# A change to a kernel

A Trainium2 kernel in raw Bass. Each change is traced through the code before it is run; then its result is given, and at the end why.

## The inputs

From the reference program:

~~~python
kernel_name = 'mk_conv_seq_d2_conv_nchw128_r2_e094ff'
~~~

The reference program's inputs, by name, type and shape:

~~~text
x: float32 [32, 64, 56, 56]
L0_conv_w1: float32 [64, 64, 3, 3]
L0_conv_gamma1: float32 [64]
L0_conv_beta1: float32 [64]
L0_conv_w2: float32 [64, 64, 3, 3]
L0_conv_gamma2: float32 [64]
L0_conv_beta2: float32 [64]
L1_conv_a: float32 [64]
L1_conv_b: float32 [64]
L1_conv_alpha_table: float32 [32, 8]
L1_conv_mix: float32 [64, 8]
L1_conv_id_gain: float32 [64]
L1_conv_bias: float32 [64]
~~~

## The kernel

This version passes the check below. Parts that the changes do not touch are left out, as marked.

~~~python
from contextlib import ExitStack
import concourse.bass as bass
from concourse import mybir
F32 = mybir.dt.float32
F16 = mybir.dt.float16
BF16 = mybir.dt.bfloat16
I32 = mybir.dt.int32
U16 = mybir.dt.uint16
ALU = mybir.AluOpType
ACT = mybir.ActivationFunctionType
AX = mybir.AxisListType
N, C, H, W = 32, 64, 56, 56
P = 2 * C
PAIRS = N // 2
PX = H * W
TAPS = 9
CENTRE = 4
TAP_PARTS = ((CENTRE, 0), *((tap, part) for tap in range(TAPS) if tap != CENTRE for part in range(2)), (CENTRE, 1))
ROWS = 7
TILE = ROWS * W
TILES = 4
BANDS = 2
BAND = H // BANDS
EARLY_TILES = 2
EARLY_ROWS = ((0, 15), (27, 43))
LATE_ROWS = ((15, 27), (43, H))
BAND_PIECES = ((0, 8), (8, 15), (15, BAND))
HB = BAND + 2
COUNTS = 2 * TILES
BANK = 512
EPS = 1e-5
SPLIT = 64.0
K = 32
R = 8
CHUNK = PX // 2
CHUNKS = 2 * PAIRS
SUB = CHUNK // 4
QUADS = 4
TABLES = 5
STEPS = 16
CENTRES = STEPS + 1
ANCHORS = CENTRES // 2 + 1
KNOTS = K + 2
T_NEAR, T_FAR, T_SQ, T_LIN, T_VAL = range(TABLES)
EDGE_QUADS = (0, 1)
MIDDLE_QUADS = (2, 3)
QUAD_ORDER = MIDDLE_QUADS + EDGE_QUADS
QUADS_OF = (QUAD_ORDER, QUAD_ORDER, EDGE_QUADS, EDGE_QUADS, EDGE_QUADS)
GROUP = 32
LIN = 6
AHEAD = 4
SHIFT = 192.0
POINT = 2.0 ** 25
TOP = 33 * POINT - 128
WIDEN = 256.0
GAMMA1, BETA1, GAMMA2, BETA2, SP_A, SP_B, ID_GAIN, BIAS, N_PAR = range(9)
(BN1_S, BN1_B, BN2_S, BN2_B, U_S, U_B, U_FLOOR, U_LO, U_HI, NEG_B2, AMP, INV_AMP, CELL_B,
 MINUS_1, N_CST) = range(15)
BN1_S_HI, BN1_B_HI, VALUE_B = U_LO, U_HI, BN1_S
def wait_past(eng, sem, count):
    if not isinstance(count, int) or count > 0:
        eng.wait_ge(sem, count)
def in_front(eng, value):
    number = value if not hasattr(value, "offset") else value.offset * 4
    if not isinstance(number, int):
        eng.to_reg(number)
    return value
def step_at(q, g):
    return 2 * (4 * (q % 2) + g) + (q in MIDDLE_QUADS)
def convolutions(nc, sem, keep, wts, par_dram, mix_t, alpha_t, x, y1, y2):
    with ExitStack() as ctx:
        def sb(name, shape, dt=F32):
            return ctx.enter_context(nc.sbuf_tensor(name, shape, dt))
# ... lines 74 to 96 left out
        amax = sb("amax", [P, 3])
        inv = sb("inv", [P, 3])
# ... lines 99 to 106 left out
        acc = ctx.enter_context(nc.psum_tensor("acc", [P, 2 * TILES, BANK], F32))
# ... lines 108 to 127 left out
        table_ready = sem("table_ready")
# ... lines 129 to 131 left out
        chain = sem("table_chain")
# ... lines 133 to 150 left out
        def inner(t, first, end):
            return rows(t, first, end)
        def rows(t, first, end):
            return t[:, :].rearrange("p (h w) -> p h w", h=H)[:, first:end, :]
        def pieces(g, conv):
            if isinstance(g, int) and g == 0:
                return [(True, first, end) for first, end in EARLY_ROWS] + [(False, first, end) for first, end in LATE_ROWS]
            return [(False, 0, H)]
        def split_up(g, conv):
            return isinstance(g, int) and g == conv * PAIRS
        def late(g):
            return g + 2
        def lo_late(g, conv):
            return g + 2 if conv == 0 else PAIRS + 1 + 2 * (g - PAIRS + 1)
        def bands(t):
            return t[:, :].rearrange("p (r h w) -> p r h w", r=2, h=HB)
        def band_inner(t):
            return bands(t)[:, :, 1:1 + BAND, :]
        def halo_row(t, band):
            own = slice(band * C, (band + 1) * C)
            row = HB - 1 if band == 0 else 0
            return bands(t)[own, :, row, :]
        def halo_of(t, band):
            return t[band * C:(band + 1) * C, :].rearrange("p (r w) -> p r w", r=2)
        def rounds(eng, conv, body):
            first, last = conv * half_rounds, (conv + 1) * half_rounds - 1
            body(first, first)
            with eng.Fori(first + 1, last) as i:
                body(i, None)
            body(last, last)
        def is_last(n):
            return n in (half_rounds - 1, 2 * half_rounds - 1)
# ... lines 183 to 197 left out
            def halo_rows(t):
                images = t.rearrange("(h c) (r x) -> h c r x", h=BANDS, r=2)
                return images[1][:, :, 0:W], images[0][:, :, CHUNK - W:CHUNK]
            def load(g, b, conv):
                if conv == 0:
                    parts = [(xin[b][:, :], x[g])]
                else:
                    below, above = halo_rows(y1[g - PAIRS])
                    parts = [(xin[b][:, :], y1[g - PAIRS]), (halo_of(halo[b], 0), below), (halo_of(halo[b], 1), above)]
                return [(to, in_front(sp, frm)) for to, frm in parts]
# ... lines 208 to 216 left out
                def load_after(g, b):
                    following = load(g + 2, b, conv)
                    used = in_front(sp, lo_late(g, conv))
                    sp.wait_ge(lo_done, used)
                    for to, frm in following:
                        sp.dma_start(to, frm).then_inc(loaded[b], 16)
                def store(g, b):
                    place = in_front(sp, dst[g - base])
                    done = in_front(sp, 2 * g + 2)
                    sp.wait_ge(evacuated, done)
                    sp.dma_start(place, yout[b][:, :]).then_inc(stored[b], 16)
# ... lines 228 to 247 left out
        def _(pool):
            done = [0]
            def link(ins):
                done[0] += 1
                ins.then_inc(pool_chain, 1)
                pool.wait_ge(pool_chain, done[0])
            link(pool.memset(avg[:, :], 0.0))
            for base in (0, -C, C):
                link(pool.affine_select(out=avg[:, :], in_=avg[:, :], compare_op=ALU.not_equal, fill=0.5,
                                        base=base, pattern=[[-1, P]], channel_multiplier=1))
            pool.memset(tmp[:, 7:8], 0.0).then_inc(averaging_ready, 1)
            link(pool.memset(keep["ident"][:, :], 0.0))
            link(pool.affine_select(out=keep["ident"][:, :], in_=keep["ident"][:, :], compare_op=ALU.not_equal, fill=1.0,
                                    base=0, pattern=[[-1, P]], channel_multiplier=1))
            link(pool.memset(ident4[:, :], 0.0))
            for g in range(4):
                link(pool.affine_select(out=ident4[:, :], in_=ident4[:, :], compare_op=ALU.not_equal, fill=1.0,
                                        base=-g * GROUP, pattern=[[-1, GROUP]], channel_multiplier=1))
            link(pool.memset(cst[:, CELL_B:CELL_B + 1], SHIFT - 0.5 + 2.0 ** -10))
            link(pool.memset(cst[:, MINUS_1:MINUS_1 + 1], -1.0))
            for q in range(QUADS):
                for g in range(4):
                    above = SHIFT + 2 * (step_at(q, g) + 1)
                    link(pool.memset(thr[g * GROUP:(g + 1) * GROUP, q:q + 1],
                                     0.5 - above if q in EDGE_QUADS else above))
                    link(pool.memset(keep["above"][g * GROUP:(g + 1) * GROUP, q:q + 1], above))
            pool.wait_ge(w_loaded[1], 32)
            link(pool.tensor_scalar(below[1][:, :], raw[1][:, :], 0.0, None, ALU.is_lt))
            link(pool.tensor_scalar(signs[1][:, :], raw[1][:, :], 0.0, None, ALU.is_gt))
            link(pool.tensor_tensor(signs[1][:, :], signs[1][:, :], below[1][:, :], ALU.subtract))
            pool.wait_ge(w_chain, 2)
            for part in range(2):
                pool.tensor_scalar(w[1][part][:, :], signs[1][:, :], row_scale[:, part:part + 1],
                                   None, ALU.mult).then_inc(second_weights_ready, 1)
            pool.wait_ge(steps_ready, 1)
            for t in range(TABLES):
                for half in range(2):
                    for q in range(QUADS):
                        for part, d in enumerate((dhi, dlo)):
                            link(pool.tensor_scalar(keep["diag"][part][:, half, t, q, :], ident4[:, :],
                                                    d[:, half, t, q:q + 1], None, ALU.mult))
            keep["diag_ready"] = (pool_chain, done[0])
        def x_bands(b, first, end):
            return xin[b][:, :].rearrange("p (r h w) -> p r h w", r=2, h=BAND)[:, :, first:end]
        def split_bands(b, part, first, end):
            return band_inner(band_split[b][part])[:, :, first:end]
# ... lines 294 to 310 left out
            def normalise(b, i):
                act.wait_ge(loaded[b], 16 * (half_rounds - 1 + b) + 48 * (i - half_rounds + 1))
                act.activation(xin[b][:, :], xin[b][:, :], ACT.Relu, bias=cst[:, BN1_B:BN1_B + 1],
                               scale=cst[:, BN1_S:BN1_S + 1]).then_inc(normed, 1)
# ... lines 315 to 354 left out
                def body(i, n):
                    hi_parts(2 * i + 1, 1, i, conv)
                    evacuate(2 * i, 0, i, conv, conv == 1 and not is_last(n))
                    if not is_last(n):
                        hi_parts(2 * i + 2, 0, i + 1, conv)
                    evacuate(2 * i + 1, 1, i, conv, conv == 1 and not is_last(n))
# ... lines 361 to 371 left out
        def _(dve):
            count = {w_chain: 0, chain: 0, tail: 0}
            def link(ins, of):
                count[of] += 1
                ins.then_inc(of, 1)
                dve.wait_ge(of, count[of])
# ... lines 378 to 386 left out
            def lo_parts(g, b, conv):
# ... lines 388 to 428 left out
                for early, first, end in pieces(g, conv):
# ... lines 430 to 435 left out
                    dve.scalar_tensor_tensor(out=inner(split[b][1], first, end), in0=inner(split[b][0], first, end),
                                             scalar=-SPLIT, in1=rows(xin[b], first, end), op0=ALU.mult,
                                             op1=ALU.add).then_inc(early_lo if early else lo_done, 1)
            def take_last_stats(g, base):
                for t in range(COUNTS):
                    k, r = divmod(t, 2)
                    dve.wait_ge(tile_done, TILES * g + k + 1)
                    dve.bn_stats(stats[:, COUNTS * (g - base) + t, :], acc[:, 2 * k + r, 0:TILE]).then_inc(counted, 1)
            def scaled_parameters():
                link(dve.tensor_scalar(par_hi[:, :], par[:, GAMMA1:BETA1 + 1], 1.0 / SPLIT, None, ALU.mult), chain)
            def most_of_stats(conv):
                dve.wait_ge(counted, (conv * PAIRS + PAIRS - 1) * COUNTS)
                link(dve.bn_aggr(most[:, :], stats[:, 0:(PAIRS - 1) * COUNTS, :]), tail)
                link(dve.tensor_scalar(most_scaled[:, :], most[:, :], 1 - 1 / PAIRS, None, ALU.mult), tail)
                link(dve.tensor_scalar(most_scaled[:, 1:2], most_scaled[:, 1:2], EPS, None, ALU.add), tail)
            def take_stats(g, b, base):
                for t in range(COUNTS):
                    part, r, k = t // 4, t // 2 % 2, t // 4 * 2 + t % 2
                    dve.wait_ge(evacuated, 2 * g + 1 + part)
                    own = slice((r * TILES + k) * TILE, (r * TILES + k + 1) * TILE)
                    dve.bn_stats(stats[:, bass.ds(COUNTS * (g - base) + t, 1), :], yout[b][:, own]).then_inc(counted, 1)
            def copy_table():
                dve.wait_ge(table_ready, 1)
                dve.tensor_copy(ctl[:, :, 2:K + 2],
                                ps_small[:, 0:3 * K].rearrange("p (l k) -> p l k", l=3)).then_inc(table_copied, 1)
            def normalised_tables():
                def col(c):
                    return cst[:, c:c + 1]
                dve.wait_ge(table_copied, 1)
                for to, at in ((0, 2), (1, 2), (K + 2, K + 1), (K + 3, K + 1)):
                    link(dve.tensor_copy(ctl[:, :, to:to + 1], ctl[:, :, at:at + 1]), chain)
                link(dve.tensor_reduce(amax[:, :], ctl[:, :, :], AX.X, ALU.max, apply_absolute_value=True), chain)
                link(dve.tensor_scalar(amax[:, :], amax[:, :], 1e-20, None, ALU.max), chain)
                link(dve.reciprocal(inv[:, :], amax[:, :]), chain)
                link(dve.tensor_scalar(inv[:, :], inv[:, :], WIDEN, None, ALU.mult), chain)
                link(dve.tensor_copy(col(INV_AMP), inv[:, 0:1]), chain)
                link(dve.tensor_scalar(col(AMP), amax[:, 0:1], 1 / WIDEN, None, ALU.mult), chain)
                for l in range(3):
                    link(dve.tensor_scalar(ctl[:, l, :], ctl[:, l, :], inv[:, l:l + 1], None, ALU.mult), chain)
            def coefficients():
                def knots(t, first, count, by):
                    return t[:, :, first:first + by * (count - 1) + 1:by]
                link(dve.memset(bend[:, :, :], 0.0), chain)
                link(dve.tensor_tensor(bend[:, :, 0:KNOTS], ctl[:, :, 0:KNOTS], ctl[:, :, 2:KNOTS + 2], ALU.add), chain)
                link(dve.scalar_tensor_tensor(out=bend[:, :, 0:KNOTS], in0=ctl[:, :, 1:KNOTS + 1], scalar=-2.0,
                                              in1=bend[:, :, 0:KNOTS], op0=ALU.mult, op1=ALU.add), chain)
                for start, first, count in ((0, 0, ANCHORS), (1, 4, ANCHORS - 1)):
                    at = slice(start, CENTRES, 2)
                    before, here, after = (knots(ctl, first + n, count, 4) for n in range(3))
                    value, slope, square = (coef[:, :, t, at] for t in (T_VAL, T_LIN, T_SQ))
                    link(dve.tensor_tensor(value, before, after, ALU.add), chain)
                    link(dve.scalar_tensor_tensor(out=value, in0=here, scalar=4.0, in1=value, op0=ALU.mult,
                                                  op1=ALU.add), chain)
                    link(dve.tensor_tensor(slope, after, before, ALU.subtract), chain)
                    link(dve.tensor_copy(square, knots(bend, first, count, 4)), chain)
                    link(dve.tensor_tensor(coef[:, :, T_NEAR, at], knots(bend, 1 + 2 * start, count, 4),
                                           square, ALU.subtract), chain)
                link(dve.tensor_tensor(coef[:, :, T_FAR, :], knots(bend, 0, CENTRES, 2), knots(bend, 2, CENTRES, 2),
                                       ALU.add), chain)
                link(dve.scalar_tensor_tensor(out=coef[:, :, T_FAR, :], in0=knots(bend, 1, CENTRES, 2), scalar=-2.0,
                                              in1=coef[:, :, T_FAR, :], op0=ALU.mult, op1=ALU.add), chain)
                for t, f in ((T_VAL, 1 / 6), (T_SQ, 1 / 2), (T_LIN, 1 / 2), (T_NEAR, 1 / 6), (T_FAR, 1 / 6)):
                    link(dve.tensor_scalar(coef[:, :, t, :], coef[:, :, t, :], f, None, ALU.mult), chain)
# ... lines 499 to 521 left out
                def col(c):
                    return cst[:, c:c + 1]
# ... lines 524 to 534 left out
            def position_bias():
                def col(c):
                    return cst[:, c:c + 1]
                dve.wait_ge(bn_ready, 2)
                link(dve.scalar_tensor_tensor(out=col(U_B), in0=col(U_S), scalar=col(BN2_B), in1=col(U_FLOOR),
                                              op0=ALU.mult, op1=ALU.add), tail)
# ... lines 541 to 603 left out
            def spline_tables():
                pe.wait_ge(small_loaded, 13 * 16)
                pe.wait_ge(evacuated, 2)
                for l, mix in enumerate((mix_sb[:, :], mix_by_group[:, 0, :], mix_by_group[:, 1, :])):
                    mm = pe.matmul(ps_small[:, l * K:(l + 1) * K], mix, alpha_sb[:, :], start=True, stop=True)
                mm.then_inc(table_ready, 1)
# ... lines 610 to 631 left out
                def begin(k):
                    wait_past(pe, evacuated, 2 * (g - 1) + 1 + (k >= 2))
                    pe.sem_inc(tile_begun, 1)
# ... lines 635 to 683 left out
                def body(i, n):
                    for b in range(2):
                        conv_pair(2 * i + b, b, w[conv], conv)
# ... lines 687 to 693 left out
def spline(nc, sem, keep, y2, x, out):
    with ExitStack() as ctx:
        def sb(name, shape, dt=F32):
            return ctx.enter_context(nc.sbuf_tensor(name, shape, dt))
# ... lines 698 to 705 left out
        offset = [sb(f"offset{b}", [P, CHUNK], I32) for b in range(2)]
        poly = [sb(f"poly{b}", [P, CHUNK]) for b in range(2)]
        far = [sb(f"far{b}", [P, CHUNK]) for b in range(2)]
        far_sq = sb("far_sq", [P, CHUNK])
        dist_sq = sb("dist_sq", [P, CHUNK])
        tab = [ctx.enter_context(nc.psum_tensor(f"tab{s}", [P, 4, BANK], F32)) for s in range(2)]
# ... lines 712 to 729 left out
        lin_ready = sem("lin_ready")
# ... lines 731 to 734 left out
        far_sq_ready = sem("far_sq_ready")
        mask_ready = sem("mask_ready")
        sign_mask_ready = sem("sign_mask_ready")
        table_ready = sem("table_summed")
        table_used = sem("table_used")
        far_part_ready = sem("far_part_ready")
        dist_sq_ready = sem("dist_sq_ready")
        square_ready = sem("square_term_ready")
        edge_block_ready = sem("edge_block_ready")
        slope_ready = sem("slope_and_far_ready")
        terms_added = sem("terms_added")
        whole = sem("chunk_whole")
        block = keep["block"]
        def cc(c):
            return cst[:, c:c + 1]
        def quarters(t):
            return t[:, :].rearrange("p (q x) -> p q x", q=4)
        def summed(c, t):
            return tab[(c + t) % 2][:, :, 0:SUB]
        def mask_of(c, q):
            return edge_mask[c % 2][EDGE_QUADS.index(q)] if q in EDGE_QUADS else middle_mask[MIDDLE_QUADS.index(q)]
        def dve_masks(c):
            return len(QUAD_ORDER) + c * len(MIDDLE_QUADS) if c >= 0 else 0
        def edge_masks(c):
            return max(c, 0) * len(EDGE_QUADS)
        def used(c, t):
            return TABLES * c + t + 1
        def sloped(c):
            return offset[c % 2][:, :].bitcast(F32)
        def image_half(t, c):
            return t[c // 2][:, (c % 2) * CHUNK:(c % 2 + 1) * CHUNK]
        def lin_of(c):
            return lin[c % LIN]
        def copies(c):
            return 256 * (c // 2 + c % 2)
        def half(t, h):
            return t[:, h * 2 * SUB:(h + 1) * 2 * SUB]
        def spread_half(h, s):
            return (cell4[0][:, 2 * s:2 * s + 2, h * 2 * SUB:(h + 1) * 2 * SUB].rearrange("p j (u x) -> p j u x", u=2),
                    tab[s][:, :, 0:SUB].rearrange("p (j u) x -> p j u x", u=2))
        def conv_buffers_free(eng):
            for b in range(2):
                eng.wait_ge(keep["y_stored"][b], 16 * PAIRS)
        @block.sync
        def _(sp):
            def load(c):
                if c < LIN:
                    sp.wait_ge(sum_ready, AHEAD)
                wait_past(sp, stored[c % LIN], 16 * (c // LIN))
                sp.dma_start(lin_of(c)[:, :], image_half(y2, c)).then_inc(y_loaded[c % LIN], 16)
            def spread(c):
                sp.wait_ge(cell_ready, c + 1)
                wait_past(sp, mask_ready, dve_masks(c - 2))
                wait_past(sp, sign_mask_ready, edge_masks(c - 2))
                wait_past(sp, edge_block_ready, c - 2)
                for g in range(4):
                    for j in range(4):
                        sp.dma_start(cell4[c % 2][g * GROUP:(g + 1) * GROUP, j, :],
                                     cell[c % 2][j * GROUP:(j + 1) * GROUP, :]).then_inc(copied[c % 2], 16)
            def store(c):
                sp.wait_ge(whole, c + 1)
                sp.dma_start(image_half(out, c), lin_of(c)[:, :]).then_inc(stored[c % LIN], 16)
            conv_buffers_free(sp)
            spread(1)
            for c in range(CHUNKS):
                if c + 4 < CHUNKS:
                    load(c + 4)
                if c + 2 < CHUNKS:
                    spread(c + 2)
                if c > 0:
                    store(c - 1)
            dst, c = image_half(out, CHUNKS - 1), CHUNKS - 1
            for half in range(2):
                own = slice(half * 2 * SUB, (half + 1) * 2 * SUB)
                sp.wait_ge(whole, CHUNKS + 2 * half + 1)
                sp.dma_start(dst[:, own], lin_of(c)[:, own]).then_inc(stored[c % LIN], 16)
            for b in range(LIN):
                sp.wait_ge(stored[b], 16 * (len(range(b, CHUNKS, LIN)) + (b == c % LIN)))
        @block.gpsimd
        def _(pool):
            def add_x(c):
                pool.wait_ge(scaled, c - AHEAD + 1)
                pool.dma_start(lin_of(c)[:, :], image_half(x, c), accum_op=ALU.add).then_inc(x_added, 16)
            def far_part(c):
                pool.wait_ge(table_used, used(c, T_FAR))
                pool.wait_ge(far_sq_ready, c + 1)
                pool.tensor_tensor(far[c % 2][:, :], far[c % 2][:, :], far_sq[:, :],
                                   ALU.mult).then_inc(far_part_ready, 1)
            def square_term(c):
                pool.wait_ge(table_used, used(c, T_SQ))
                pool.wait_ge(dist_sq_ready, c + 1)
                pool.tensor_tensor(poly[c % 2][:, :], poly[c % 2][:, :], dist_sq[:, :],
                                   ALU.mult).then_inc(square_ready, 1)
            def add_terms(c):
                pool.wait_ge(square_ready, c + 1)
                pool.wait_ge(table_used, used(c, T_VAL))
                pool.tensor_tensor(far[c % 2][:, :], far[c % 2][:, :], poly[c % 2][:, :],
                                   ALU.add).then_inc(terms_added, 1)
            for c in range(CHUNKS):
                if AHEAD <= c + 3 < CHUNKS:
                    add_x(c + 3)
                far_part(c)
                square_term(c)
                if c < CHUNKS - 1:
                    add_terms(c)
        @block.scalar
        def _(act):
            def scale(c):
                act.wait_ge(y_loaded[c % LIN], 16 * (c // LIN + 1))
                act.activation(lin_of(c)[:, :], lin_of(c)[:, :], ACT.Identity, scale=cc(BN2_S)).then_inc(scaled, 1)
            def position(c):
                if c < AHEAD:
                    act.wait_ge(sum_ready, c + 1)
                else:
                    act.wait_ge(x_added, 16 * (c - AHEAD + 1))
                if c >= 2:
                    act.wait_ge(offset_ready, c - 1)
                    act.wait_ge(cell_ready, c - 1)
                act.activation(place[c % 2][:, :], lin_of(c)[:, :], ACT.Identity, bias=cc(U_B),
                               scale=cc(U_S)).then_inc(place_ready, 1)
            def cells(c):
                act.wait_ge(fixed_ready, c + 1)
                if c == 2:
                    act.wait_ge(spread_ready, 4)
                elif c > 2:
                    act.wait_ge(copied[c % 2], copies(c - 2))
                upper = place[c % 2][:, :].bitcast(U16)[:, 1:2 * CHUNK:2]
                act.activation(cell[c % 2][:, :], upper, ACT.Identity, bias=cc(CELL_B),
                               scale=2.0 ** -9).then_inc(cell_ready, 1)
            def position_half(h):
                act.wait_ge(sum_ready if h else sum_half, 1)
                act.activation(half(place[0], h), half(lin_of(0), h), ACT.Identity, bias=cc(U_B),
                               scale=cc(U_S)).then_inc(place_ready if h else place_half, 1)
            def cells_half(h):
                act.wait_ge(fixed_ready if h else fixed_half, 1)
                upper = place[0][:, :].bitcast(U16)[:, h * 4 * SUB + 1:(h + 1) * 4 * SUB:2]
                act.activation(half(cell[0], h), upper, ACT.Identity, bias=cc(CELL_B),
                               scale=2.0 ** -9).then_inc(cell_ready if h else cell_half, 1)
            def take_spread(h, s):
                act.wait_ge(spread_ready, 2 * h + s + 1)
                to, frm = spread_half(h, s)
                act.activation(to, frm, ACT.Copy).then_inc(taken_by_act, 1)
            def distance(c):
                act.wait_ge(offset_ready, c + 1)
                wait_past(act, terms_added, c - 1)
                act.activation(poly[c % 2][:, :], offset[c % 2][:, :], ACT.Abs, scale=1 / POINT).then_inc(dist_ready, 1)
            def far_distance(c):
                act.wait_ge(dist_ready, c + 1)
                wait_past(act, whole, c - 1)
                act.activation(far[c % 2][:, :], poly[c % 2][:, :], ACT.Relu, bias=cc(MINUS_1)).then_inc(far_ready, 1)
            def far_square(c):
                act.wait_ge(far_ready, c + 1)
                wait_past(act, far_part_ready, c)
                act.activation(far_sq[:, :], far[c % 2][:, :], ACT.Square).then_inc(far_sq_ready, 1)
            def distance_square(c):
                act.wait_ge(offset_ready, c + 1)
                wait_past(act, square_ready, c)
                act.activation(dist_sq[:, :], offset[c % 2][:, :], ACT.Square, scale=1 / POINT).then_inc(dist_sq_ready, 1)
            def edge(c, q):
                act.wait_ge(copied[c % 2], copies(c))
                wait_past(act, table_ready, TABLES * (c - 1))
                blocks = slice(0, 3 if q == EDGE_QUADS[0] else 4)
                act.activation(mask_of(c, q)[:, blocks, :], cell4[c % 2][:, blocks, :], ACT.Sign,
                               bias=thr[:, q:q + 1]).then_inc(sign_mask_ready, 1)
# ... lines 899 to 932 left out
        def _(dve):
            def total(c):
                dve.wait_ge(y_loaded[c], 16)
                dve.wait_ge(x_loaded[c], 16)
                y_in, x_in = keep["opening"](c)
                dve.scalar_tensor_tensor(out=lin[c][:, :], in0=y_in[:, :], scalar=cc(BN2_S), in1=x_in[:, :],
                                         op0=ALU.mult, op1=ALU.add).then_inc(sum_ready, 1)
            def total_half(h):
                dve.wait_ge(y_loaded[0], 16)
                dve.wait_ge(x_loaded[0], 16)
                y_in, x_in = keep["opening"](0)
                dve.scalar_tensor_tensor(out=half(lin[0], h), in0=half(y_in, h), scalar=cc(BN2_S), in1=half(x_in, h),
                                         op0=ALU.mult, op1=ALU.add).then_inc(sum_ready if h else sum_half, 1)
            def fixed_half_chunk(h):
                dve.wait_ge(place_ready if h else place_half, 1)
                dve.tensor_scalar(half(place[0], h).bitcast(I32), half(place[0], h), cc(U_LO), cc(U_HI), ALU.max,
                                  ALU.min).then_inc(fixed_ready if h else fixed_half, 1)
            def take_spread(h, s):
                dve.wait_ge(spread_ready, 2 * h + s + 1)
                to, frm = spread_half(h, s)
                dve.tensor_copy(to, frm).then_inc(taken_by_dve, 1)
            def value_constants():
                dve.tensor_scalar(cc(NEG_B2), cc(BN2_B), -1.0, None, ALU.mult).then_inc(constants, 1)
                dve.scalar_tensor_tensor(out=cc(VALUE_B), in0=par[:, ID_GAIN:ID_GAIN + 1], scalar=cc(BN2_B),
                                         in1=par[:, BIAS:BIAS + 1], op0=ALU.mult, op1=ALU.add).then_inc(constants, 1)
                dve.wait_ge(constants, 2)
                for name in ("first", "plain"):
                    base = keep[name][:, T_VAL:T_VAL + 1]
                    dve.scalar_tensor_tensor(out=base, in0=cc(VALUE_B), scalar=cc(INV_AMP), in1=base, op0=ALU.mult,
                                             op1=ALU.add).then_inc(constants, 1)
                dve.wait_ge(constants, 4)
            def linear(c):
                dve.wait_ge(place_ready, c + 1)
                dve.tensor_scalar(lin_of(c)[:, :], lin_of(c)[:, :], cc(NEG_B2),
                                  par[:, ID_GAIN:ID_GAIN + 1], ALU.max, ALU.mult).then_inc(lin_ready, 1)
            def fixed(c):
                dve.wait_ge(place_ready, c + 1)
                dve.tensor_scalar(place[c % 2][:, :].bitcast(I32), place[c % 2][:, :], cc(U_LO), cc(U_HI), ALU.max,
                                  ALU.min).then_inc(fixed_ready, 1)
            def offsets(c):
                dve.wait_ge(fixed_ready, c + 1)
                wait_past(dve, slope_ready, c - 1)
                wait_past(dve, dist_sq_ready, c - 1)
                dve.tensor_scalar(offset[c % 2][:, :], place[c % 2][:, :].bitcast(I32), 5, 5,
                                  ALU.logical_shift_left, ALU.arith_shift_right).then_inc(offset_ready, 1)
            def middle(c, q):
                dve.wait_ge(copied[c % 2], copies(c))
                dve.wait_ge(table_ready, used(c - 1, T_FAR))
                dve.tensor_scalar(mask_of(c, q)[:, :, :], cell4[c % 2][:, :, :], thr[:, q:q + 1], None,
                                  ALU.is_ge).then_inc(mask_ready, 1)
            def edge_block(c):
                dve.wait_ge(copied[c % 2], copies(c))
                wait_past(dve, table_ready, TABLES * (c - 1))
                q = EDGE_QUADS[0]
                dve.tensor_scalar(mask_of(c, q)[:, 3, :], cell4[c % 2][:, 3, :], keep["above"][:, q:q + 1], 2.0,
                                  ALU.is_ge, ALU.mult).then_inc(edge_block_ready, 1)
            def first_masks(h, quads):
                dve.wait_ge(taken_by_act, 2 * h + 1)
                dve.wait_ge(taken_by_dve, 1)
                own = slice(h * 2 * SUB, (h + 1) * 2 * SUB)
                for q in quads:
                    dve.tensor_scalar(mask_of(0, q)[:, :, own], cell4[0][:, :, own], keep["above"][:, q:q + 1],
                                      2.0 if q in EDGE_QUADS else 1.0, ALU.is_ge,
                                      ALU.mult).then_inc(mask_ready if h else mask_half, 1)
            def base(c, t):
                return (keep["plain"] if c == 0 else first)[:, t:t + 1]
            def near_cube(c):
                dve.wait_ge(far_ready, c + 1)
                dve.wait_ge(table_ready, used(c, T_NEAR))
                dve.scalar_tensor_tensor(out=quarters(poly[c % 2]), in0=summed(c, T_NEAR), scalar=base(c, T_NEAR),
                                         in1=quarters(poly[c % 2]), op0=ALU.add, op1=ALU.mult).then_inc(table_used, 1)
            def far_cube(c):
                dve.wait_ge(far_sq_ready, c + 1)
                dve.wait_ge(table_ready, used(c, T_FAR))
                dve.scalar_tensor_tensor(out=quarters(far[c % 2]), in0=summed(c, T_FAR), scalar=base(c, T_FAR),
                                         in1=quarters(far[c % 2]), op0=ALU.add, op1=ALU.mult).then_inc(table_used, 1)
            def square(c):
                dve.wait_ge(table_used, used(c, T_NEAR))
                dve.wait_ge(table_ready, used(c, T_SQ))
                dve.scalar_tensor_tensor(out=quarters(poly[c % 2]), in0=summed(c, T_SQ), scalar=base(c, T_SQ),
                                         in1=quarters(poly[c % 2]), op0=ALU.add,
                                         op1=ALU.add).then_inc(table_used, 1)
            def slope(c):
                dve.wait_ge(dist_ready, c + 1)
                dve.wait_ge(dist_sq_ready, c + 1)
                dve.wait_ge(table_ready, used(c, T_LIN))
                dve.scalar_tensor_tensor(out=quarters(sloped(c)), in0=summed(c, T_LIN), scalar=base(c, T_LIN),
                                         in1=quarters(offset[c % 2]), op0=ALU.add, op1=ALU.mult).then_inc(table_used, 1)
            def slope_and_far(c):
                dve.wait_ge(table_used, used(c, T_LIN))
                dve.wait_ge(far_part_ready, c + 1)
                dve.scalar_tensor_tensor(out=far[c % 2][:, :], in0=sloped(c), scalar=1 / POINT,
                                         in1=far[c % 2][:, :], op0=ALU.mult, op1=ALU.add).then_inc(slope_ready, 1)
            def value(c):
                dve.wait_ge(slope_ready, c + 1)
                dve.wait_ge(table_ready, used(c, T_VAL))
                dve.scalar_tensor_tensor(out=quarters(far[c % 2]), in0=summed(c, T_VAL), scalar=base(c, T_VAL),
                                         in1=quarters(far[c % 2]), op0=ALU.add, op1=ALU.add).then_inc(table_used, 1)
            def finish(c):
                dve.wait_ge(terms_added, c + 1)
                dve.wait_ge(lin_ready, c + 1)
                dve.scalar_tensor_tensor(out=lin_of(c)[:, :], in0=far[c % 2][:, :], scalar=cc(AMP),
                                         in1=lin_of(c)[:, :], op0=ALU.mult, op1=ALU.add).then_inc(whole, 1)
            def last_terms():
                c = CHUNKS - 1
                dve.wait_ge(slope_ready, CHUNKS)
                dve.wait_ge(square_ready, CHUNKS)
                dve.tensor_tensor(poly[c % 2][:, :], poly[c % 2][:, :], far[c % 2][:, :],
                                  ALU.add).then_inc(terms_added, 1)
            def closing_quarters():
                c = CHUNKS - 1
                dve.wait_ge(terms_added, CHUNKS)
                dve.wait_ge(lin_ready, CHUNKS)
                for sub in range(4):
                    own = slice(sub * SUB, (sub + 1) * SUB)
                    dve.wait_ge(table_ready, used(c, T_VAL) + sub)
                    dve.scalar_tensor_tensor(out=poly[c % 2][:, own], in0=summed(c, T_VAL)[:, sub, :],
                                             scalar=base(c, T_VAL), in1=poly[c % 2][:, own], op0=ALU.add,
                                             op1=ALU.add).then_inc(table_used, 1)
                    dve.wait_ge(table_used, used(c, T_VAL) + sub)
                    dve.scalar_tensor_tensor(out=lin_of(c)[:, own], in0=poly[c % 2][:, own], scalar=cc(AMP),
                                             in1=lin_of(c)[:, own], op0=ALU.mult, op1=ALU.add).then_inc(whole, 1)
            for h in range(2):
                total_half(h)
            for h in range(2):
                fixed_half_chunk(h)
            total(1)
# ... lines 1060 to 1064 left out
            first_masks(1, QUAD_ORDER)
            value_constants()
            total(2)
            near_cube(0)
            fixed(2)
            total(3)
            far_cube(0)
            linear(0)
            edge_block(1)
            middle(1, MIDDLE_QUADS[0])
            square(0)
            offsets(1)
            slope(0)
            middle(1, MIDDLE_QUADS[1])
            slope_and_far(0)
            value(0)
            linear(1)
            linear(2)
            for c in range(1, CHUNKS):
                if c > 1:
                    value(c - 1)
                if c + 2 < CHUNKS:
                    fixed(c + 2)
                    linear(c + 2)
                near_cube(c)
                finish(c - 1)
                if c + 1 < CHUNKS:
                    edge_block(c + 1)
                far_cube(c)
                if c + 1 < CHUNKS:
                    middle(c + 1, MIDDLE_QUADS[0])
                square(c)
                if c + 1 < CHUNKS:
                    offsets(c + 1)
                slope(c)
                if c + 1 < CHUNKS:
                    middle(c + 1, MIDDLE_QUADS[1])
                slope_and_far(c)
            last_terms()
            closing_quarters()
        @block.tensor
        def _(pe):
            def product(c, t, q, sub):
                for part in range(2):
                    for j in range(4):
                        mm = pe.matmul(tab[(c + t) % 2][j * GROUP:(j + 1) * GROUP, sub, 0:SUB],
                                       keep["diag"][part][:, j % 2, t, q, :],
                                       mask_of(c, q)[:, j, sub * SUB:(sub + 1) * SUB],
                                       start=(q == QUADS_OF[t][0] and part == 0),
                                       stop=(q == QUADS_OF[t][-1] and part == 1))
                return mm
            def spread_cells(h, s):
                pe.wait_ge(cell_ready if h else cell_half, 1)
                if h:
                    pe.wait_ge(taken_by_dve if s else taken_by_act, 1)
                ones = keep["ident"][:, :].bitcast(BF16)
                for j in (2 * s, 2 * s + 1):
                    for u in range(2):
                        for g in range(4):
                            mm = pe.matmul(tab[s][g * GROUP:(g + 1) * GROUP, 2 * (j % 2) + u, 0:SUB],
                                           ones[:, 2 * GROUP * j + 1:2 * GROUP * (j + 1):2],
                                           cell[0][:, (2 * h + u) * SUB:(2 * h + u + 1) * SUB], start=True, stop=True)
                mm.then_inc(spread_ready, 1)
            def first_table():
                for h in range(2):
                    for q in QUAD_ORDER:
                        pe.wait_ge(taken_by_act, 2)
                        pe.wait_ge(mask_ready if h else mask_half, QUAD_ORDER.index(q) + 1)
                        for sub in (2 * h, 2 * h + 1):
                            mm = product(0, T_NEAR, q, sub)
                mm.then_inc(table_ready, 1)
            def wait_for_mask(c, q):
                if q in EDGE_QUADS:
                    pe.wait_ge(sign_mask_ready, edge_masks(c - 1) + EDGE_QUADS.index(q) + 1)
                    if q == EDGE_QUADS[0]:
                        pe.wait_ge(edge_block_ready, c)
                else:
                    pe.wait_ge(mask_ready, dve_masks(c - 1) + MIDDLE_QUADS.index(q) + 1)
            def table(c, t):
                wait_past(pe, table_used, used(c, t) - 2)
                if c == CHUNKS - 1 and t == T_VAL:
                    for sub in range(4):
                        for q in QUADS_OF[t]:
                            mm = product(c, t, q, sub)
                        mm.then_inc(table_ready, 1)
                    return
                for q in QUADS_OF[t]:
                    if t == 0:
                        wait_for_mask(c, q)
                    for sub in range(4):
                        mm = product(c, t, q, sub)
                mm.then_inc(table_ready, 1)
            pe.wait_ge(*keep["diag_ready"])
            for h in range(2):
                for s in range(2):
                    spread_cells(h, s)
            first_table()
            pe.wait_ge(taken_by_act, 3)
# ... lines 1163 to 1166 left out
def build(nc, x, w1, w2, par_dram, mix_t, alpha_t, out):
    y1 = nc.dram_tensor("y1_scratch", (PAIRS, P, PX), F32).ap()
    y2 = nc.dram_tensor("y2_scratch", (PAIRS, P, PX), F32).ap()
    x_pairs = x.rearrange("(j a) c h w -> j (a c) (h w)", a=2)
    out_pairs = out.rearrange("(j a) c h w -> j (a c) (h w)", a=2)
    with ExitStack() as ctx:
        def sb(name, shape, dt=F32):
            return ctx.enter_context(nc.sbuf_tensor(name, shape, dt))
        def sem(name):
            return ctx.enter_context(nc.semaphore(name))
# ... lines 1177 to 1195 left out
def kernel(x, L0_conv_w1, L0_conv_gamma1, L0_conv_beta1, L0_conv_w2, L0_conv_gamma2, L0_conv_beta2,
# ... lines 1197 to 1210 left out
    args = [nc.dram_tensor("in_" + name, a.shape, F32, kind="ExternalInput").ap() for name, a in arrays.items()]
    out = nc.dram_tensor("out", (N, C, H, W), F32, kind="ExternalOutput").ap()
# ... lines 1213 to 1216 left out
~~~

## The check

Each version is built for the chip and then run in the instruction-level simulator with its race detector on. The run must end, and the outputs must be finite and agree with the reference within bounds. A version can fail by a data race, a semaphore race, a deadlock, NaN or inf, wrong values, a read of memory that it has not written, or a refusal by the build. The simulator fills memory that was never written with NaN and refuses most reads of bytes that still belong to an earlier tile.

## Change 1, to the kernel above

~~~diff
--- before.py
+++ after.py
@@ -45,17 +45,19 @@
 EDGE_QUADS = (0, 1)
 MIDDLE_QUADS = (2, 3)
 QUAD_ORDER = MIDDLE_QUADS + EDGE_QUADS
-QUADS_OF = (QUAD_ORDER, QUAD_ORDER, EDGE_QUADS, EDGE_QUADS, EDGE_QUADS)
+NEAR_ORDER = (2, 0, 1, 3)
+FAR_ORDER = (2, 3, 0, 1)
+QUADS_OF = (NEAR_ORDER, FAR_ORDER, EDGE_QUADS, EDGE_QUADS, EDGE_QUADS)
 GROUP = 32
 LIN = 6
 AHEAD = 4
 SHIFT = 192.0
 POINT = 2.0 ** 25
 TOP = 33 * POINT - 128
-WIDEN = 256.0
+ROOT_EXPONENT = 60
 GAMMA1, BETA1, GAMMA2, BETA2, SP_A, SP_B, ID_GAIN, BIAS, N_PAR = range(9)
 (BN1_S, BN1_B, BN2_S, BN2_B, U_S, U_B, U_FLOOR, U_LO, U_HI, NEG_B2, AMP, INV_AMP, CELL_B,
- MINUS_1, N_CST) = range(15)
+ MINUS_1, ROOT, N_CST) = range(16)
 BN1_S_HI, BN1_B_HI, VALUE_B = U_LO, U_HI, BN1_S
 def wait_past(eng, sem, count):
     if not isinstance(count, int) or count > 0:
@@ -466,10 +468,17 @@
                     link(dve.tensor_copy(ctl[:, :, to:to + 1], ctl[:, :, at:at + 1]), chain)
                 link(dve.tensor_reduce(amax[:, :], ctl[:, :, :], AX.X, ALU.max, apply_absolute_value=True), chain)
                 link(dve.tensor_scalar(amax[:, :], amax[:, :], 1e-20, None, ALU.max), chain)
+                link(dve.tensor_scalar(amax[:, :].bitcast(I32), amax[:, :].bitcast(I32), 24, None,
+                                       ALU.logical_shift_right), chain)
+                link(dve.tensor_scalar(amax[:, :].bitcast(I32), amax[:, :].bitcast(I32), ROOT_EXPONENT, None,
+                                       ALU.add), chain)
+                link(dve.tensor_scalar(amax[:, :].bitcast(I32), amax[:, :].bitcast(I32), 23, None,
+                                       ALU.logical_shift_left), chain)
+                link(dve.tensor_scalar(col(ROOT), amax[:, 0:1], 1 / POINT, None, ALU.mult), chain)
+                link(dve.tensor_tensor(amax[:, :], amax[:, :], amax[:, :], ALU.mult), chain)
                 link(dve.reciprocal(inv[:, :], amax[:, :]), chain)
-                link(dve.tensor_scalar(inv[:, :], inv[:, :], WIDEN, None, ALU.mult), chain)
                 link(dve.tensor_copy(col(INV_AMP), inv[:, 0:1]), chain)
-                link(dve.tensor_scalar(col(AMP), amax[:, 0:1], 1 / WIDEN, None, ALU.mult), chain)
+                link(dve.tensor_copy(col(AMP), amax[:, 0:1]), chain)
                 for l in range(3):
                     link(dve.tensor_scalar(ctl[:, l, :], ctl[:, l, :], inv[:, l:l + 1], None, ALU.mult), chain)
             def coefficients():
@@ -742,7 +751,9 @@
         square_ready = sem("square_term_ready")
         edge_block_ready = sem("edge_block_ready")
         slope_ready = sem("slope_and_far_ready")
-        terms_added = sem("terms_added")
+        square_added = [sem(f"square_term_added{b}") for b in range(2)]
+        last_square_added = sem("last_square_term_added")
+        middle_used = sem("middle_masks_used")
         whole = sem("chunk_whole")
         block = keep["block"]
         def cc(c):
@@ -825,18 +836,16 @@
                 pool.wait_ge(dist_sq_ready, c + 1)
                 pool.tensor_tensor(poly[c % 2][:, :], poly[c % 2][:, :], dist_sq[:, :],
                                    ALU.mult).then_inc(square_ready, 1)
-            def add_terms(c):
+            def add_square(c):
                 pool.wait_ge(square_ready, c + 1)
-                pool.wait_ge(table_used, used(c, T_VAL))
-                pool.tensor_tensor(far[c % 2][:, :], far[c % 2][:, :], poly[c % 2][:, :],
-                                   ALU.add).then_inc(terms_added, 1)
-            for c in range(CHUNKS):
+                pool.wait_ge(lin_ready, c + 1)
+                pool.dma_start(lin_of(c)[:, :], poly[c % 2][:, :], accum_op=ALU.add).then_inc(square_added[c % 2], 16)
+            for c in range(CHUNKS - 1):
                 if AHEAD <= c + 3 < CHUNKS:
                     add_x(c + 3)
                 far_part(c)
                 square_term(c)
-                if c < CHUNKS - 1:
-                    add_terms(c)
+                add_square(c)
         @block.scalar
         def _(act):
             def scale(c):
@@ -876,7 +885,7 @@
                 act.activation(to, frm, ACT.Copy).then_inc(taken_by_act, 1)
             def distance(c):
                 act.wait_ge(offset_ready, c + 1)
-                wait_past(act, terms_added, c - 1)
+                wait_past(act, square_added[c % 2], 16 * (c // 2))
                 act.activation(poly[c % 2][:, :], offset[c % 2][:, :], ACT.Abs, scale=1 / POINT).then_inc(dist_ready, 1)
             def far_distance(c):
                 act.wait_ge(dist_ready, c + 1)
@@ -889,7 +898,7 @@
             def distance_square(c):
                 act.wait_ge(offset_ready, c + 1)
                 wait_past(act, square_ready, c)
-                act.activation(dist_sq[:, :], offset[c % 2][:, :], ACT.Square, scale=1 / POINT).then_inc(dist_sq_ready, 1)
+                act.activation(dist_sq[:, :], offset[c % 2][:, :], ACT.Square, scale=cc(ROOT)).then_inc(dist_sq_ready, 1)
             def edge(c, q):
                 act.wait_ge(copied[c % 2], copies(c))
                 wait_past(act, table_ready, TABLES * (c - 1))
@@ -977,7 +986,7 @@
                                   ALU.logical_shift_left, ALU.arith_shift_right).then_inc(offset_ready, 1)
             def middle(c, q):
                 dve.wait_ge(copied[c % 2], copies(c))
-                dve.wait_ge(table_ready, used(c - 1, T_FAR))
+                dve.wait_ge(middle_used, c)
                 dve.tensor_scalar(mask_of(c, q)[:, :, :], cell4[c % 2][:, :, :], thr[:, q:q + 1], None,
                                   ALU.is_ge).then_inc(mask_ready, 1)
             def edge_block(c):
@@ -1029,28 +1038,38 @@
                 dve.scalar_tensor_tensor(out=quarters(far[c % 2]), in0=summed(c, T_VAL), scalar=base(c, T_VAL),
                                          in1=quarters(far[c % 2]), op0=ALU.add, op1=ALU.add).then_inc(table_used, 1)
             def finish(c):
-                dve.wait_ge(terms_added, c + 1)
-                dve.wait_ge(lin_ready, c + 1)
+                dve.wait_ge(table_used, used(c, T_VAL))
+                dve.wait_ge(square_added[c % 2], 16 * (c // 2 + 1))
                 dve.scalar_tensor_tensor(out=lin_of(c)[:, :], in0=far[c % 2][:, :], scalar=cc(AMP),
                                          in1=lin_of(c)[:, :], op0=ALU.mult, op1=ALU.add).then_inc(whole, 1)
-            def last_terms():
+            def last_far_part():
+                c = CHUNKS - 1
+                dve.wait_ge(table_used, used(c, T_FAR))
+                dve.wait_ge(far_sq_ready, CHUNKS)
+                dve.tensor_tensor(far[c % 2][:, :], far[c % 2][:, :], far_sq[:, :],
+                                  ALU.mult).then_inc(far_part_ready, 1)
+            def last_square_term():
+                c = CHUNKS - 1
+                dve.wait_ge(table_used, used(c, T_SQ))
+                dve.wait_ge(dist_sq_ready, CHUNKS)
+                dve.tensor_tensor(poly[c % 2][:, :], poly[c % 2][:, :], dist_sq[:, :],
+                                  ALU.mult).then_inc(square_ready, 1)
+                dve.wait_ge(square_ready, CHUNKS)
+                dve.wait_ge(lin_ready, CHUNKS)
+                dve.tensor_tensor(lin_of(c)[:, :], lin_of(c)[:, :], poly[c % 2][:, :],
+                                  ALU.add).then_inc(last_square_added, 1)
+            def closing_quarters():
                 c = CHUNKS - 1
                 dve.wait_ge(slope_ready, CHUNKS)
-                dve.wait_ge(square_ready, CHUNKS)
-                dve.tensor_tensor(poly[c % 2][:, :], poly[c % 2][:, :], far[c % 2][:, :],
-                                  ALU.add).then_inc(terms_added, 1)
-            def closing_quarters():
-                c = CHUNKS - 1
-                dve.wait_ge(terms_added, CHUNKS)
-                dve.wait_ge(lin_ready, CHUNKS)
+                dve.wait_ge(last_square_added, 1)
                 for sub in range(4):
                     own = slice(sub * SUB, (sub + 1) * SUB)
                     dve.wait_ge(table_ready, used(c, T_VAL) + sub)
-                    dve.scalar_tensor_tensor(out=poly[c % 2][:, own], in0=summed(c, T_VAL)[:, sub, :],
-                                             scalar=base(c, T_VAL), in1=poly[c % 2][:, own], op0=ALU.add,
+                    dve.scalar_tensor_tensor(out=far[c % 2][:, own], in0=summed(c, T_VAL)[:, sub, :],
+                                             scalar=base(c, T_VAL), in1=far[c % 2][:, own], op0=ALU.add,
                                              op1=ALU.add).then_inc(table_used, 1)
                     dve.wait_ge(table_used, used(c, T_VAL) + sub)
-                    dve.scalar_tensor_tensor(out=lin_of(c)[:, own], in0=poly[c % 2][:, own], scalar=cc(AMP),
+                    dve.scalar_tensor_tensor(out=lin_of(c)[:, own], in0=far[c % 2][:, own], scalar=cc(AMP),
                                              in1=lin_of(c)[:, own], op0=ALU.mult, op1=ALU.add).then_inc(whole, 1)
             for h in range(2):
                 total_half(h)
@@ -1068,50 +1087,51 @@
             near_cube(0)
             fixed(2)
             total(3)
+            offsets(1)
+            middle(1, MIDDLE_QUADS[0])
             far_cube(0)
+            edge_block(1)
             linear(0)
-            edge_block(1)
-            middle(1, MIDDLE_QUADS[0])
             square(0)
-            offsets(1)
             slope(0)
-            middle(1, MIDDLE_QUADS[1])
             slope_and_far(0)
             value(0)
-            linear(1)
-            linear(2)
             for c in range(1, CHUNKS):
-                if c > 1:
-                    value(c - 1)
+                middle(c, MIDDLE_QUADS[1])
+                if c == 1:
+                    linear(1)
+                    linear(2)
                 if c + 2 < CHUNKS:
                     fixed(c + 2)
                     linear(c + 2)
                 near_cube(c)
-                finish(c - 1)
                 if c + 1 < CHUNKS:
+                    offsets(c + 1)
+                    middle(c + 1, MIDDLE_QUADS[0])
                     edge_block(c + 1)
                 far_cube(c)
-                if c + 1 < CHUNKS:
-                    middle(c + 1, MIDDLE_QUADS[0])
+                if c == CHUNKS - 1:
+                    last_far_part()
                 square(c)
-                if c + 1 < CHUNKS:
-                    offsets(c + 1)
+                finish(c - 1)
+                if c == CHUNKS - 1:
+                    last_square_term()
                 slope(c)
-                if c + 1 < CHUNKS:
-                    middle(c + 1, MIDDLE_QUADS[1])
                 slope_and_far(c)
-            last_terms()
+                if c < CHUNKS - 1:
+                    value(c)
             closing_quarters()
         @block.tensor
         def _(pe):
-            def product(c, t, q, sub):
+            def product(c, t, q, sub, order=None):
+                order = order or QUADS_OF[t]
                 for part in range(2):
                     for j in range(4):
                         mm = pe.matmul(tab[(c + t) % 2][j * GROUP:(j + 1) * GROUP, sub, 0:SUB],
                                        keep["diag"][part][:, j % 2, t, q, :],
                                        mask_of(c, q)[:, j, sub * SUB:(sub + 1) * SUB],
-                                       start=(q == QUADS_OF[t][0] and part == 0),
-                                       stop=(q == QUADS_OF[t][-1] and part == 1))
+                                       start=(q == order[0] and part == 0),
+                                       stop=(q == order[-1] and part == 1))
                 return mm
             def spread_cells(h, s):
                 pe.wait_ge(cell_ready if h else cell_half, 1)
@@ -1131,7 +1151,7 @@
                         pe.wait_ge(taken_by_act, 2)
                         pe.wait_ge(mask_ready if h else mask_half, QUAD_ORDER.index(q) + 1)
                         for sub in (2 * h, 2 * h + 1):
-                            mm = product(0, T_NEAR, q, sub)
+                            mm = product(0, T_NEAR, q, sub, QUAD_ORDER)
                 mm.then_inc(table_ready, 1)
             def wait_for_mask(c, q):
                 if q in EDGE_QUADS:
@@ -1153,6 +1173,8 @@
                         wait_for_mask(c, q)
                     for sub in range(4):
                         mm = product(c, t, q, sub)
+                    if t == T_FAR and q == MIDDLE_QUADS[-1]:
+                        mm.then_inc(middle_used, 1)
                 mm.then_inc(table_ready, 1)
             pe.wait_ge(*keep["diag_ready"])
             for h in range(2):
~~~

### Trace

1. The hunks, in order.
 - Constants: `NEAR_ORDER = (2, 0, 1, 3)` and `FAR_ORDER = (2, 3, 0, 1)` replace `QUAD_ORDER` in `QUADS_OF`; `WIDEN` goes; `cst` gains column `ROOT`.
 - `normalised_tables`: integer operations on `amax`, a square, new AMP and INV_AMP.
 - Semaphores: `terms_added` out; `square_added[2]`, `last_square_added`, `middle_used` in.
 - GpSimd: `add_terms` becomes `add_square`, an accumulating DMA from `poly` into `lin`; the loop stops at chunk 30.
 - ScalarE: `distance` waits on `square_added`; `distance_square` scales by `cc(ROOT)`.
 - VectorE: `middle` waits on `middle_used`; `finish`, the tail and the issue order change.
 - TensorE: `product` takes an order; FAR increments `middle_used`.

2. Is the exponent arithmetic right? The lower bound 1e-20 makes `amax` positive, with biased exponent e. A shift right by 24 gives e>>1, adding 60 stays below 2^24 and is exact, and the shift left by 23 gives the float 2^((e>>1)-67). The Trainium skill's scalar-operand page says logical shifts act on raw bits, while arithmetic is fp32; both uses fit. For e=127: 63+60=123, 2^-4, squared 2^-8, so 1 becomes 256. For e=128: 64+60=124, 2^-3, squared 2^-6, so 2 becomes 128. Scaled controls lie in 128 to 512. A fourth difference over 6 stays near 1365, a moderate number for any split of the diagonals. At 1e-20, e=60, and the square is 2^-74, whose reciprocal is finite. Every operation goes through `link`, so each read follows a completed write.

3. Does the algebra hold? `ROOT` is taken before the squaring, so it is sqrt(AMP)/POINT, and `dist_sq` = AMP·d². `poly` after `square` holds near·d + square, so the product is AMP times the old square term. It is added to `lin` directly, while `finish` adds AMP·`far`. The sum equals the old one. `far_sq` and `slope` are unscaled and stay inside `far`. INV_AMP is the reciprocal of AMP, as the value base needs. `cc(ROOT)` is a [P,1] SBUF scale, legal on ScalarE; `offset_ready`, from VectorE after the chain, orders its write first.

4. Is the new DMA's source or destination touched early? `add_square(c)` waits `square_ready >= c+1`, its own product's completion, and `lin_ready >= c+1`. `linear(c)` follows `place_ready`, and for c>=4 `position` waited `x_added`; so the earlier accumulate has landed. The skill's DMA page warns that nothing holds an accumulate's bytes in between. Here `finish(c)` waits `square_added[c % 2] >= 16*(c//2+1)`: chunk 0 needs 16, chunk 2 needs 32, chunk 30 needs 256, and the even chunks 0..30 are 16 DMAs. `store` and the next load come after `whole`.

5. Can two DMAs on one `square_added` mix their partial counts? DMA c+2 needs a new `poly`, whose `distance(c+2)` waits 16*((c+2)//2). For chunk 2 that is 16, DMA 0 complete; for chunk 31 it is 240, the 15 odd DMAs 1..29. So DMA c+2 is not issued until DMA c has landed. The same wait closes the overwrite of `poly`. `far` reuse still rests on `whole >= c-1`, that is `finish(c-2)`.

6. `middle_used`: each `table(c, T_FAR)` increments once at q=3, the second quad of FAR_ORDER. TensorE completes in order, so NEAR's reads and q=2 are also done. `middle(c)` waits c: chunk 1 waits 1, from FAR of chunk 0; chunk 31 waits 31. FAR's last matmul is q=1, so `table_ready` goes on a different instruction. Both middle masks are free then.

7. Mask counts in NEAR_ORDER: chunk 1 q=2 needs `mask_ready` 5, q=0 needs sign 1 and block 1, q=1 needs sign 2, q=3 needs 6. VectorE issues `middle(1,2)`, `middle(1,3)`, `middle(2,2)`, which is 5, 6, 7. For later chunks the same order holds. `start` is on q=2 for both tables, once per bank and quadrant. `first_table` passes QUAD_ORDER, whose first is also 2, matching its mask waits.

8. Does the early `offsets(c+1)` overwrite a live buffer? It waits `slope_ready >= c` and `dist_sq_ready >= c`, covering chunk c-1's readers; `slope` had also waited `dist_ready`. `offsets(1)` uses the unused second buffer. `fixed(1)` lies among omitted lines 1060 to 1064, unchanged.

9. Is there a cycle? In iteration c, `middle(c,3)` precedes `near_cube(c)`. `middle(c+1,2)` before `far_cube(c)` needs FAR of chunk c, which waits `table_used >= 5c`, reached by `value(c-1)`. Its copy comes from sync iteration c-1, which needs `middle(c-1,3)` and cell c+1, all from VectorE iteration c-1 or earlier. `finish(c-1)` after `square(c)` needs the GpSimd work of chunk c-1, whose `lin_ready` c was reached earlier. `far_distance(c+1)` needs that `finish`, and only iteration c+1 uses it. ScalarE's issue loop is left out; in the old order `distance(c+1)` already waited for an `offsets(c+1)` placed after `square(c)`, so that loop had fed VectorE this far.

10. The tail. `far_part_ready` and `square_ready` gain a second engine. Can the increments mix? `last_far_part` waits `far_sq_ready` 32, and `far_square(31)` waited `far_part_ready` 31, so all GpSimd increments come first. `dist_sq_ready` 32 follows `square_ready` 31 likewise. `last_square_term` waits its own product and `lin_ready` 32; `closing_quarters` waits `last_square_added`. `table_used` stands at 159 after slope and becomes 160 to 163, matching 160+sub. `whole` goes from 31 to 35, and sync waits 33 and 35.

11. `value(c)` at the loop's end keeps `table_used` in the order near, far, square, slope, value. `finish(c)` waits 5c+5 and so reads a finished `far`. One column and a net three semaphores are small growth; the full totals are not printed.

12. No fault follows from the printed lines. The riskiest access is the accumulating DMA into `lin`, closed before by `pool.wait_ge(lin_ready, c + 1)` and after by `dve.wait_ge(square_added[c % 2], 16 * (c // 2 + 1))`. The remaining doubt is the omitted ScalarE order. The forecast is a pass.

Verdict before the run: it passes the check (chance of passing: 82 in 100).

### Result

The version passed the check. It also gave the right result on a Trainium2 chip.

## Why change 1 passed

A near version failed with a semaphore race:

~~~text
SemaphoreRace: Pool (I-6077) increments semaphore 186:square_term_added from 16 to 32 and is not ordered after Activation (I-6461)'s wait for it >= 16, which can be met by Pool (I-6066) (incremented it to 16) and also by this update: on hardware the wait may pass after either.
~~~

From that version to this one:

~~~diff
--- before.py
+++ after.py
@@ -752,5 +752,5 @@
         edge_block_ready = sem("edge_block_ready")
         slope_ready = sem("slope_and_far_ready")
-        square_added = sem("square_term_added")
+        square_added = [sem(f"square_term_added{b}") for b in range(2)]
         last_square_added = sem("last_square_term_added")
         middle_used = sem("middle_masks_used")
@@ -840,5 +840,5 @@
                 pool.wait_ge(square_ready, c + 1)
                 pool.wait_ge(lin_ready, c + 1)
-                pool.dma_start(lin_of(c)[:, :], poly[c % 2][:, :], accum_op=ALU.add).then_inc(square_added, 16)
+                pool.dma_start(lin_of(c)[:, :], poly[c % 2][:, :], accum_op=ALU.add).then_inc(square_added[c % 2], 16)
             for c in range(CHUNKS - 1):
                 if AHEAD <= c + 3 < CHUNKS:
@@ -886,5 +886,5 @@
             def distance(c):
                 act.wait_ge(offset_ready, c + 1)
-                wait_past(act, square_added, 16 * (c - 1))
+                wait_past(act, square_added[c % 2], 16 * (c // 2))
                 act.activation(poly[c % 2][:, :], offset[c % 2][:, :], ACT.Abs, scale=1 / POINT).then_inc(dist_ready, 1)
             def far_distance(c):
@@ -1040,5 +1040,5 @@
             def finish(c):
                 dve.wait_ge(table_used, used(c, T_VAL))
-                dve.wait_ge(square_added, 16 * (c + 1))
+                dve.wait_ge(square_added[c % 2], 16 * (c // 2 + 1))
                 dve.scalar_tensor_tensor(out=lin_of(c)[:, :], in0=far[c % 2][:, :], scalar=cc(AMP),
                                          in1=lin_of(c)[:, :], op0=ALU.mult, op1=ALU.add).then_inc(whole, 1)
~~~

The place most easily broken is the completion count of the accumulating DMAs from `poly` into `lin`.

In the near version all chunks shared `square_added`, and `distance(c)` waited `16 * (c - 1)`. The message has a Pool update from 16 to 32 unordered after an Activation wait for >= 16. The counts fit the DMA of chunk 1 and the wait of `distance(2)`; that pairing is likely. Nothing made chunk 1's DMA come after that wait, or after the completion of chunk 0's DMA. The rule is in the message and in the Trainium skill's DMA page: a transfer's engines finish separately, so two transfers in flight on one semaphore can fill a count before the first has landed. `distance(2)` could then overwrite `poly[0]` while it was still being read; that damage was not run.

Here `square_added[c % 2]` splits the counts. Before DMA c+2, `distance(c+2)` must pass `16 * ((c+2) // 2)`, which is DMA c complete, because `near_cube`, `square` and `square_term` of c+2 all follow it. The `finish(c)` wait is also earlier: VectorE issues `finish(c)` in iteration c+1, before `near_cube(c+2)`. So at most one DMA per semaphore is in flight, and each wait precedes that semaphore's next increment.

The trace in hindsight. Step 5 decided it, with the right cause; it tested the `distance` waits, and left unsaid that `finish(c)` waits before DMA c+2.

Step 9 is false in "all from VectorE iteration c-1 or earlier": `cell_ready` comes from ScalarE's `cells`, and `spread(c+1)` also waits for `sign_mask_ready` >= 2(c-1), incremented by ScalarE's `edge`.

Step 2 is false in "Scaled controls lie in 128 to 512": that is the range of the largest magnitude above the 1e-20 floor; other controls may be smaller.

Step 9 rested on the omitted ScalarE order, and step 6's increment from chunk 0 on the omitted end of the TensorE block. The pass settles both for this program.

To carry over. When a change adds DMAs that complete on a shared semaphore, check for each wait that the next DMA on that semaphore cannot be issued until the wait has passed or the DMAs that it counts have completed. Alternating semaphores by buffer parity suffices when reuse of the buffer already waits for its previous DMA.
